# A change to a kernel

A Trainium2 kernel in raw Bass for eight cores. Each change is traced through the code before it is run; then its result is given, and at the end why.

## The inputs

The reference program's inputs, by name, type and shape, before any split over the cores:

~~~text
L0_attn_a_x: float32 [2, 2048, 256]
L0_attn_a_wq: float32 [256, 48]
L0_attn_a_wk: float32 [256, 48]
L0_attn_a_wv: float32 [256, 256]
L0_attn_a_wo: float32 [256, 256]
L0_attn_a_head_dirs: float32 [16, 3]
L0_attn_a_scale: float32 [1]
L0_attn_b_w_qkv: float32 [768, 256]
L0_attn_b_b_qkv: float32 [768]
L0_attn_b_w_out: float32 [256, 256]
L0_attn_b_b_out: float32 [256]
L0_ffn_router_w: float32 [256, 8]
L0_ffn_router_b: float32 [8]
L0_ffn_expert_w: float32 [8, 256, 256]
L0_ffn_expert_b: float32 [8, 256]
~~~

## The kernel

This version passes the check below. Parts that the changes do not touch are left out, as marked.

~~~python
from contextlib import ExitStack
import numpy as np
import concourse.bass as bass
from concourse import mybir
F32 = mybir.dt.float32
BF16 = mybir.dt.bfloat16
ALU = mybir.AluOpType
ACT = mybir.ActivationFunctionType
AX = mybir.AxisListType.X
ds = bass.ds
P = 128
N_CORES = 8
B, T, C, H = 2, 2048, 256, 16
HD = C // H
KC = C // P
NT = T // P
CH = 4
NCH = NT // CH
CW = CH * P
# ... lines 20 to 22 left out
OWN_TILES = OWN // P
CHUNK_STEPS = 3
LN_EPS = 1e-5
MASKED = -1e30
BANK = 512
A_TERMS = [(0, 0), (0, 1), (0, 2), (1, 0), (1, 1), (2, 0)]
A_D = 4
A_ROWS = A_D * len(A_TERMS)
# ... lines 31 to 33 left out
RING1, RING2 = 3, 3
# ... lines 35 to 37 left out
PAIRS = NT // 2
# ... lines 39 to 42 left out
    def __init__(self, eng, sem, base=0):
        self.eng, self.sem, self.base, self.n = eng, sem, base, 0
# ... lines 45 to 48 left out
def hybrid_kernel(nc, io):
    with ExitStack() as whole:
        def sb(name, shape, dt=F32, ctx=whole):
            return ctx.enter_context(nc.sbuf_tensor(name, shape, dt))
        def ps(name, shape, dt=F32, ctx=whole):
            return ctx.enter_context(nc.psum_tensor(name, shape, dt))
        VO = sb("VO", [P, H, NT, HD])
# ... lines 56 to 58 left out
        X = sb("X", [P, NT, C])
        own_out = X[:, CH:CH + OWN_TILES, :]
        parts_a = {s: nc.dram_tensor(f"parts_a_{s}", [H, len(A_TERMS), A_D, T], BF16).ap() for s in "qk"}
        parts_b = {s: nc.dram_tensor(f"parts_b_{s}", [H, 3, HD, T], BF16).ap() for s in "qk"}
# ... lines 63 to 65 left out
        def chunk_stats(link, n, scratch):
# ... lines 67 to 76 left out
            link(nc.vector.tensor_scalar(RS[:, ds(n * CH, CH)], meanvar[:, :, 1], LN_EPS, None, ALU.add))
        def normalise_tile(out, tile):
            return nc.vector.tensor_scalar(out, X[:, ds(tile, 1), :].rearrange("p a n -> p (a n)"),
                                           MEAN[:, ds(tile, 1)], RS[:, ds(tile, 1)], ALU.subtract, ALU.mult)
        def rstd_stage(name):
            with ExitStack() as ctx:
                rooted = ctx.enter_context(nc.semaphore(name + "_rooted"))
                with nc.Block() as block:
                    @block.scalar
                    def _(act):
                        nc.scalar.activation(RS[:], RS[:], ACT.Sqrt).then_inc(rooted, 1)
                    @block.vector
                    def _(dve):
                        dve.wait_ge(rooted, 1)
                        nc.vector.reciprocal(RS[:], RS[:])
        def buffers_a(ctx):
            q1 = [sb(f"aa_q1_{i}", [P, T], BF16, ctx=ctx) for i in range(2)]
            k1 = [sb(f"aa_k1_{i}", [P, T], BF16, ctx=ctx) for i in range(2)]
            q2 = [sb(f"aa_q2_{i}", [P, T], BF16, ctx=ctx) for i in range(2)]
            k2 = [sb(f"aa_k2_{i}", [P, T], BF16, ctx=ctx) for i in range(2)]
            vst = [sb(f"aa_vst{i}", [P, NT, 32], ctx=ctx) for i in range(2)]
            upper = sb("aa_upper", [P, BANK], ctx=ctx)
            identb = sb("aa_identb", [P, P], BF16, ctx=ctx)
            mparts = sb("aa_mparts", [P, P], BF16, ctx=ctx)
# ... lines 101 to 109 stand in the diff
                st = stats_scratch("pa", ctx)
                wqk = sb("pa_wqk", [P, KC, 112], ctx=ctx)
                wv = sb("pa_wv", [P, KC, C], ctx=ctx)
                spread = sb("pa_spread", [112, P], ctx=ctx)
                qscale = sb("pa_qscale", [P, 1], ctx=ctx)
                xn = sb("pa_xn", [P, CH, C], ctx=ctx)
                xnT = [sb(f"pa_xnT{i}", [P, KC, CW], ctx=ctx) for i in range(2)]
# ... lines 117 to 133 stand in the diff
                    def _(sp):
                        def load_rows(c):
                            sp.dma_start(X[:, c * CH:(c + 1) * CH, :],
                                         io["x"][c * CW:(c + 1) * CW].rearrange("(t p) c -> p t c", p=P)).then_inc(x_in[c], 16)
# ... lines 138 to 146 left out
                        sp.dma_start(own[:], io["own"]).then_inc(later_in, 16)
                        sp.dma_start(wo[:], io["wo"].rearrange("(k p) n -> p k n", p=P)).then_inc(later_in, 16)
                        sp.wait_ge(cleared, 1)
                        sp.dma_start(upper[:, BANK - P:], io["masks"][0]).then_inc(later_in, 16)
                        n_store = 2 * len(A_TERMS)
                        def store(c, which):
# ... lines 153 to 174 stand in the diff
                        for v in vst:
                            link(nc.gpsimd.memset(v[:], 0.0))
                            nc.gpsimd.memset(v[:, :, HD], 1.0)
                        nc.gpsimd.memset(mparts[:].bitcast(mybir.dt.uint32), 0)
                        nc.gpsimd.memset(zeros[:], 0.0)
                        nc.gpsimd.memset(rsum[:], 0.0)
                        pool.wait_ge(ident_in, 16)
                        nc.gpsimd.tensor_copy(identb[:], identf[:])
                    @block.vector
                    def _(dve):
# ... lines 185 to 187 left out
                        def normalise(n):
                            dve.wait_ge(rooted, n + 1)
                            scales = RS[:, ds(n * CH, CH)]
                            nc.vector.reciprocal(scales, scales).then_inc(scales_ready, 1)
                            dve.wait_ge(scales_ready, n + 1)
# ... lines 193 to 198 stand in the diff
                        for n in range(NCH):
                            if n + 1 < NCH:
# ... lines 201 to 216 stand in the diff
                            act.wait_ge(stat_steps, (n + 1) * CHUNK_STEPS)
                            scales = RS[:, ds(n * CH, CH)]
                            nc.scalar.activation(scales, scales, ACT.Sqrt).then_inc(rooted, 1)
                        def copy_turned(n, par):
                            act.wait_ge(transposed, n + 1)
                            nc.scalar.activation(xnT[par][:], psT[:], ACT.Copy).then_inc(xnT_ready, 1)
# ... lines 223 to 225 left out
                        root(1)
                        for n in range(NCH):
                            if n + 1 < NCH:
# ... lines 229 to 242 stand in the diff
                            pe.wait_ge(xnT_ready, n)
                            for t in range(CH):
                                pe.wait_ge(normed, n * CH + (t + 1))
# ... lines 246 to 251 stand in the diff
                        for n in range(NCH):
                            tokens = xnT[n % 2]
                            pe.wait_ge(xnT_ready, n + 1)
                            pe.wait_ge(q_taken, n)
                            for k in range(KC):
                                last = nc.tensor.matmul(psQ[0:112, :], wqk[:, k, :], tokens[:, k, :], start=(k == 0), stop=(k == KC - 1))
                            last.then_inc(q_ready, 1)
# ... lines 259 to 265 stand in the diff
                                for k in range(KC):
# ... lines 267 to 272 stand in the diff
            m0 = max(0, -(-(first_tile - strip) // CH))
            if m0 >= CH:
                return None
            moving = weights.rearrange("p (m j n) -> p m j n", j=CH, n=P)[:, m0:, strip, :]
# ... lines 277 to 283 stand in the diff
            first_unit = {i: n for n, (i, _, _) in reversed(list(enumerate(units2)))}
            last_unit = {i: n for n, (i, _, _) in enumerate(units2)}
            pt_bufs = 4
# ... lines 287 to 297 stand in the diff
                mrow = sb("aa_mrow", [3 * NT, P], BF16, ctx=ctx)
                u = sb("aa_u", [P, BANK], ctx=ctx)
                ps1 = [ps(f"aa_ps1_{i}", [P, BANK], ctx=ctx) for i in range(RING1)]
                ps2 = [ps(f"aa_ps2_{i}", [P, BANK], ctx=ctx) for i in range(RING2)]
                acc = ps("aa_acc", [P, BANK], ctx=ctx)
                psT = ps("aa_psT", [P, CH, P], ctx=ctx)
                psM = psT[:, 0, :].bitcast(BF16)[:, 0:P]
# ... lines 305 to 311 stand in the diff
                m_turned, m_row, m_in = sem("m_turned"), sem("m_row"), sem("m_in")
                v_copied, acc_copied = sem("v_copied"), sem("acc_copied")
                u_turned, normalised = sem("u_turned"), sem("normalised")
                summed, max_steps = sem("summed"), sem("max_steps")
                max_links, split_links = CH, 5
                def all_steps(eng, step):
                    for head in range(H):
                        step(head, head % 2, head // 2)
                def at_first(s):
                    return s == 0
                def has_head(s, n):
                    return s + n < H
# ... lines 324 to 338 stand in the diff
                        load(2, q1[0], k1[0], 0, in1[0])
                        load_max(0, 0)
                        def step(s, par, half):
                            if has_head(s, 3):
                                sp.wait_ge(ready1, n1 * (s + 2))
                                load(s + 3, q1[1 - par], k1[1 - par], 0, in1[1 - par])
                            if has_head(s, 1):
                                load_max(s + 1, 1 - par)
                            if has_head(s, 2):
                                sp.wait_ge(ready2, n2 * (s + 1))
                                load(s + 2, q2[par], k2[par], SIDE2, in2[par])
                        all_steps(sp, step)
                    @block.vector
                    def _(dve):
                        link = Linked(dve, exchanged)
                        def own_chunk_first(chunk, kept):
# ... lines 355 to 357 left out
                            for c in range(1, NCH):
                                mine = own[:, c:c + 1]
# ... lines 360 to 366 left out
                        def normalise(head):
                            dve.wait_ge(u_turned, head + 1)
                            nc.vector.reciprocal(rsum[:], u_view[:, :, :, HD]).then_inc(summed, 1)
                            dve.wait_ge(summed, head + 1)
                            nc.vector.tensor_tensor(head_out(head), u_view[:, :, :, 0:HD],
# ... lines 372 to 386 stand in the diff
                                steps(nc.vector.tensor_tensor(pmax[:, 0, CH * c:], pmax[:, 0, CH * c:], pmax[:, c, CH * c:], ALU.max))
                            dve.wait_ge(split, head * split_links)
                            steps(nc.vector.tensor_scalar(negmax[:], pmax[:, 0, :], -1.0, None, ALU.mult))
                        for head in range(H):
                            maxima(head)
# ... lines 392 to 396 left out
                        own_chunk_first(out_of(slice(0, H - 1)), kept_out[:, 0:H - 1, :])
                        normalise(H - 1)
                        dve.wait_ge(normalised, H)
                        own_chunk_first(out_of(slice(H - 1, H)), kept_out[:, H - 1:H, :])
                    @block.gpsimd
                    def _(pool):
# ... lines 403 to 409 left out
                        def copy_values(head, par):
                            src = VO[:, ds(head, 1), :, :].rearrange("p a t d -> p (a t) d")
                            nc.gpsimd.tensor_copy(vst[par][:, :, 0:HD], src).then_inc(v_copied, 1)
                        def split_max(head):
                            pool.wait_ge(max_steps, head * max_links + max_links)
                            pool.wait_ge(m_turned, head)
                            high, mid, low = (mparts[:, i * NT:(i + 1) * NT] for i in range(3))
# ... lines 417 to 424 left out
                        def step(s, par, half):
# ... lines 426 to 435 left out
                    def _(act):
                        def copy_acc(head):
                            act.wait_ge(pv_done, head * NT + NT)
                            act.wait_ge(u_turned, head)
                            nc.scalar.activation(u[:], acc[:], ACT.Copy).then_inc(acc_copied, 1)
                        def copy_max_row(head):
                            act.wait_ge(m_turned, head + 1)
                            act.wait_ge(m_in, head * 16)
                            nc.scalar.activation(mrow[:], psM[0:3 * NT, :], ACT.Copy).then_inc(m_row, 1)
                        copy_max_row(0)
                        def step(s, par, half):
                            for n, (i, c0, c1) in enumerate(units2):
# ... lines 448 to 454 left out
                                base = c1 - BANK
                                nc.scalar.activation(pt[i % pt_bufs][:, c0:c1], ps2[(s * n2 + n) % RING2][:, c0 - base:],
                                                     ACT.Exp).then_inc(exped, 1)
                        all_steps(act, step)
                        copy_acc(H - 1)
                    @block.tensor
                    def _(pe):
# ... lines 462 to 468 stand in the diff
                            nc.tensor.matmul(ps1[number % RING1][:, 0:c1 - c0], q1[head % 2][rows, i * P:(i + 1) * P], k1[head % 2][rows, c0:c1],
                                             start=True, stop=True).then_inc(ready1, 1)
                        def scores2(head, par, n, rows):
                            i, c0, c1 = units2[n]
                            number = head * n2 + n
                            if number >= RING2:
                                pe.wait_ge(exped, number - RING2 + 1)
                            nc.tensor.matmul(ps2[number % RING2][:, c0 - (c1 - BANK):], k2[par][rows, i * P:(i + 1) * P], q2[par][rows, c0:c1],
                                             start=True, stop=True).then_inc(ready2, 1)
                        def product(head, par, i):
# ... lines 479 to 484 left out
                            for j in range(CH):
                                mm = times_values(acc, j, vst[par][:, i, :], pt[i % pt_bufs][:], i, (i == 0, i == NT - CH + j))
# ... lines 487 to 492 left out
                                last = nc.tensor.transpose(psT[:, m, :], u[:, m * P:(m + 1) * P], identf[:])
                            last.then_inc(u_turned, 1)
                        def turn_max(head):
# ... lines 496 to 502 stand in the diff
                            scores1(number, whole)
                        def step(s, par, half):
                            pe.wait_ge(in2[par], half * 32 + 32)
                            pe.wait_ge(m_in, s * 16 + 16)
                            n, columns = min(ahead1 + s * n1, H * n1), 0
                            for m, (i, c0, c1) in enumerate(units2):
                                columns += c1 - c0
                                share = min(ahead1 + s * n1 + n1 * columns // sum(b - a for _, a, b in units2), H * n1)
                                scores2(s, par, m, half2 if n < H * n1 else whole)
# ... lines 512 to 536 left out
        def out_project_stage(name, w_name, b_name, load_next, n_chunks, w_early=None):
            with ExitStack() as ctx:
                def sem(n):
                    return ctx.enter_context(nc.semaphore(f"{name}_{n}"))
# ... lines 541 to 551 left out
                with nc.Block() as block:
                    @block.sync
                    def _(sp):
# ... lines 555 to 559 left out
                    if by_head:
                        @block.scalar
                        def _(act):
# ... lines 563 to 570 left out
                    def _(pe):
# ... lines 572 to 599 left out
                    def _(dve):
# ... lines 601 to 606 left out
                        def back(c):
# ... lines 608 to 612 left out
                            nc.vector.tensor_tensor(x_chunk, psY[c % 2][:], x_chunk, ALU.add).then_inc(added, 1)
# ... lines 614 to 622 left out
        def ffn_weights(name, ctx):
# ... lines 624 to 628 left out
            w_in = ctx.enter_context(nc.semaphore(f"{name}_w_in"))
            def load(sp):
                for k in range(KC):
                    sp.dma_start(ew[:, k, :, :], io["expert_w"][:, k * P:(k + 1) * P, :].rearrange("e p d -> p e d")).then_inc(w_in, 16)
                sp.dma_start(eb[:], io["expert_b"]).then_inc(w_in, 16)
                sp.dma_start(rw[:], io["router_w"].rearrange("(k p) n -> p k n", p=P)).then_inc(w_in, 16)
                sp.dma_start(rb[:], io["router_b"]).then_inc(w_in, 16)
                sp.dma_start(countdown[:], io["countdown"]).then_inc(w_in, 16)
            return (ew, eb, rw, rb, countdown, w_in), load
        def ffn_stage(name, weights, n_chunks, stats_after, load_next=None):
            ew, eb, rw, rb, countdown, w_in = weights
            HALF = NE // 2
            with ExitStack() as ctx:
                def sem(n):
                    return ctx.enter_context(nc.semaphore(f"{name}_{n}"))
# ... lines 644 to 671 left out
                with nc.Block() as block:
                    if load_next is not None:
                        @block.sync
                        def _(sp):
                            load_next(sp)
                    @block.scalar
                    def _(act):
                        def copy_turned(n, par):
                            act.wait_ge(turned, n + 1)
                            nc.scalar.activation(xnT[par][:], psT[:], ACT.Copy).then_inc(xnT_ready, 1)
                        def chunk(n, par, more):
# ... lines 683 to 685 left out
                            nc.scalar.activation(gateT[:], psG, ACT.Copy).then_inc(gateT_ready, 1)
# ... lines 687 to 692 left out
                    def _(pe):
# ... lines 694 to 700 left out
                        def expert_unit(n, par, u):
                            t, half = u // 2, u % 2
# ... lines 703 to 736 left out
                    def _(dve):
# ... lines 738 to 742 left out
                        def route(n):
# ... lines 744 to 747 left out
                            nc.vector.tensor_tensor(logit[:], logit[:], over_experts(top[:]), ALU.subtract).then_inc(shifted, 1)
# ... lines 749 to 759 left out
                        def chunk(n, more):
                            route(n)
                            link = Linked(dve, x_steps, n * x_links)
                            for u in range(units):
                                t, half = u // 2, u % 2
# ... lines 765 to 781 left out
        def project_b_weights(ctx):
            w = sb("pb_w", [P, KC, 3 * C], ctx=ctx)
            bias = sb("pb_bias", [P, 3 * C], ctx=ctx)
            w_in = ctx.enter_context(nc.semaphore("pb_w_in"))
            def load(sp):
                sp.dma_start(w[:], io["w_qkv"].rearrange("(k p) n -> p k n", p=P)).then_inc(w_in, 16)
                sp.dma_start(bias[:], io["b_qkv"]).then_inc(w_in, 16)
            return (w, bias, w_in), load
        def buffers_b(ctx):
# ... lines 791 to 795 left out
            vst = sb("ab_vst", [P, NT, 32], ctx=ctx)
            first_in = ctx.enter_context(nc.semaphore("ab_first_in"))
# ... lines 798 to 801 left out
        def load_q_stack(engine, q, head, cols, done):
            row = 0
            for part, terms in Q_RUNS:
                src = parts_b["q"][head:head + 1, part, :, cols].broadcast_to([terms, HD, cols.stop - cols.start])
                engine.dma_start(q[row:row + terms * HD, cols], src).then_inc(done, 16)
                row += terms * HD
        def load_k_stack(engine, k, head, cols, done):
            row = 0
            for terms in K_RUNS:
                src = parts_b["k"][head:head + 1, 0:terms, :, cols].rearrange("a e d t -> (a e d) t")
                engine.dma_start(k[row:row + terms * HD, cols], src).then_inc(done, 16)
                row += terms * HD
        def ffn_and_project_b_stage(ffn, proj, stacks_b):
            q0, k0, two, minus_one, per_right, vst, first_in = stacks_b
            ew, eb, rw, rb, countdown, f_in = ffn
            w, bias, w_in = proj
            PAIRS_E, HB = NE // 2, 2 * C // P
# ... lines 819 to 824 left out
            with ExitStack() as ctx:
                def sem(n):
                    return ctx.enter_context(nc.semaphore(f"fp_{n}"))
# ... lines 828 to 842 left out
                rest = sb("pb_rest", [P, HB, CW], ctx=ctx)
                part = [sb(f"pb_part{i}", [P, HB, CW], BF16, ctx=ctx) for i in range(3)]
# ... lines 845 to 858 left out
                high, mid, low, stored = sem("high"), sem("mid"), sem("low"), sem("stored")
                cleared = sem("cleared")
# ... lines 861 to 876 left out
                with nc.Block() as block:
                    @block.sync
                    def _(sp):
                        for r in range(NCH):
                            if r == NCH - 1:
                                sp.wait_ge(stored, r * n_stores * 16)
                                sp.wait_ge(cleared, 2)
                                most = slice(0, r * CW)
                                load_q_stack(sp, q0, 0, most, first_in)
                                load_k_stack(sp, k0, 0, most, first_in)
                            for i, made in enumerate((high, mid, low)):
                                for blk in range(HB):
                                    sp.wait_ge(made, HB * r + blk + 1)
                                    heads = (blk % 2) * (H // 2)
                                    dst = parts_b["qk"[2 * blk // HB]][heads:heads + H // 2, i, :, ds(r * CW, CW)]
                                    sp.dma_start(dst, part[i][:, blk, :]).then_inc(stored, 16)
                        sp.wait_ge(stored, NCH * n_stores * 16)
                        load_q_stack(sp, q0, 0, slice((NCH - 1) * CW, T), first_in)
                    @block.gpsimd
                    def _(pool):
# ... lines 897 to 901 left out
                        for r in range(NCH):
                            for blk in range(HB):
                                pool.wait_ge(mid, HB * r + blk + 1)
                                pool.wait_ge(stored, r * (n_stores * 16))
                                nc.gpsimd.tensor_tensor(part[2][:, blk, :], rest[:, blk, :], part[1][:, blk, :],
                                                        ALU.subtract).then_inc(low, 1)
                    @block.scalar
                    def _(act):
                        def copy_turned_f(n):
                            act.wait_ge(turnedF, n + 1)
                            nc.scalar.activation(xnTF[n % 2][:], psT[:], ACT.Copy).then_inc(xnTF_ready, 1)
                        def copy_turned_b(m):
                            act.wait_ge(turnedB, m + 1)
                            nc.scalar.activation(xnTB[:], psT[:], ACT.Copy).then_inc(xnTB_ready, 1)
# ... lines 916 to 927 left out
                        def high_part(r, blk):
                            this = r * W_UNITS + R_AT + blk
                            act.wait_ge(w_ready, this + 1)
                            act.wait_ge(stored, r * (n_stores * 16))
                            nc.scalar.activation(part[0][:, blk, :], psW[this % RING_W][:], ACT.Copy).then_inc(high, 1)
                        def mid_part(r, blk):
                            act.wait_ge(w_taken, r * W_UNITS + R_AT + blk + 1)
                            nc.scalar.activation(part[1][:, blk, :], rest[:, blk, :], ACT.Copy).then_inc(mid, 1)
                        copy_turned_f(0)
                        for n in range(NCH + 2):
# ... lines 938 to 959 left out
                            if n < NCH:
                                act.wait_ge(gates_turned, n + 1)
                                nc.scalar.activation(gateT[:], psG, ACT.Copy).then_inc(gateT_ready, 1)
# ... lines 963 to 969 left out
                        act.wait_ge(stored, NCH * n_stores * 16)
                        load_k_stack(act, k0, 0, slice((NCH - 1) * CW, T), first_in)
                    @block.tensor
                    def _(pe):
# ... lines 974 to 1090 left out
                    def _(dve):
# ... lines 1092 to 1104 left out
                        def shift_logits(n):
# ... lines 1106 to 1109 left out
                            nc.vector.tensor_tensor(logit[:], logit[:], over_experts(top[:]), ALU.subtract).then_inc(shifted, 1)
# ... lines 1111 to 1137 left out
                        def take_qk(m, t):
                            this = m * W_UNITS + QK_AT + t
                            dve.wait_ge(w_ready, this + 1)
                            nc.vector.tensor_tensor(qk[m % 2][:, t, :], psW[this % RING_W][:], bias[:, 0:2 * C], ALU.add).then_inc(w_taken, 1)
# ... lines 1142 to 1149 left out
                        def take_rest(r, blk):
                            this = r * W_UNITS + R_AT + blk
                            dve.wait_ge(high, r * HB + blk + 1)
                            if r > 0:
                                dve.wait_ge(low, (r - 1) * HB + blk + 1)
                            nc.vector.tensor_tensor(rest[:, blk, :], psW[this % RING_W][:], part[0][:, blk, :],
                                                    ALU.subtract).then_inc(w_taken, 1)
                        def sum_squares(m):
                            dve.wait_ge(unit_ready, 2 * m)
                            for j, group in enumerate(square_groups(m)):
                                dve.wait_ge(squared, m + j + 1)
                                tiles = square[:, group, :].rearrange("p t (h d) -> p (t h) d", d=HD)
                                nc.vector.tensor_reduce(norm[:, group.start * 2 * H:group.stop * 2 * H], tiles, AX, ALU.add).then_inc(summed, 1)
# ... lines 1163 to 1241 left out
        def attention_b_stage(stacks_b):
# ... lines 1243 to 1246 left out
            q0, k0, two, minus_one, per_right, vst, first_in = stacks_b
# ... lines 1248 to 1257 left out
            with ExitStack() as ctx:
                def sem(name):
                    return ctx.enter_context(nc.semaphore("ab_" + name))
# ... lines 1261 to 1266 left out
                rsum = sb("ab_rsum", [P, OWN_TILES], ctx=ctx)
# ... lines 1268 to 1276 left out
                cleared, stacks_in = sem("cleared"), [first_in, sem("stacks_in1")]
# ... lines 1278 to 1287 left out
                def number(head, kind, n):
# ... lines 1289 to 1298 left out
                with nc.Block() as block:
                    @block.sync
                    def _(sp):
                        def load(head):
                            load_q_stack(sp, qs[head % 2], head, slice(0, T), stacks_in[head % 2])
                            load_k_stack(sp, ks[head % 2], head, slice(0, T), stacks_in[head % 2])
                        sp.wait_ge(cleared, 2)
                        load(1)
                        for h in range(2, H):
                            sp.wait_ge(c_ready, number(h - 1, "cosines", 0))
                            load(h)
                    @block.tensor
                    def _(pe):
                        def unit(head, kind, n):
# ... lines 1313 to 1315 left out
                            for a in range(2):
# ... lines 1317 to 1320 left out
                                cols = ds(q0 + a * BANK, BANK)
# ... lines 1322 to 1378 left out
                    def _(dve):
                        def clip_cosines(head, p):
                            if head > 0:
                                dve.wait_ge(pv_done, (head - 1) * PAIRS + p + 1)
                            for n in range(p * per_pair, (p + 1) * per_pair):
                                dve.wait_ge(c_ready, number(head, "cosines", n) + 1)
# ... lines 1385 to 1387 left out
                        def pair_signs(head, p):
                            dve.wait_ge(c_taken, number(head, "cosines", (p + 1) * per_pair))
                            nc.vector.tensor_scalar(neg[:, 2 * p:2 * p + 2, :], f[:, 2 * p:2 * p + 2, :], 0.0, ONE8,
                                                    ALU.is_lt, ALU.mult).then_inc(neg_ready, 2)
                        def tangents(head, p):
                            dve.wait_ge(rooted, head * PAIRS + p + 1)
                            for n in range(p * per_pair, (p + 1) * per_pair):
                                dve.wait_ge(c_ready, number(head, "numerators", n) + 1)
# ... lines 1396 to 1544 left out
    for half in (0, 64):
# ... lines 1546 to 1552 left out
    row, col = np.indices((P, P))
    upper = np.where(col > row, MASKED, 0.0).astype(f)
# ... lines 1555 to 1568 left out
        own = np.zeros((P, NCH), np.int32)
# ... lines 1570 to 1585 left out
~~~

## The check

Each version is built for the chip and then run in the instruction-level simulator with its race detector on. The run must end, and the outputs must be finite and agree with the reference within bounds. A version can fail by a data race, a semaphore race, a deadlock, NaN or inf, wrong values, a read of memory that it has not written, or a refusal by the build. The simulator fills memory that was never written with NaN and refuses most reads of bytes that still belong to an earlier tile.

## Change 1, to the kernel above

~~~diff
--- before.py
+++ after.py
@@ -101,9 +101,18 @@
             zeros = sb("aa_zeros", [P, NT], ctx=ctx)
             rsum = sb("aa_rsum", [P, CH, CH], ctx=ctx)
             own = sb("aa_own", [P, NCH], mybir.dt.int32, ctx=ctx)
-            return q1, k1, q2, k2, vst, upper, identb, mparts, zeros, rsum, own
+            pmax = sb("aa_pmax", [P, CH, NT], ctx=ctx)
+            ready1, taken1 = ctx.enter_context(nc.semaphore("aa_ready1")), ctx.enter_context(nc.semaphore("aa_taken1"))
+            return q1, k1, q2, k2, vst, upper, identb, mparts, zeros, rsum, own, pmax, ready1, taken1
+        UNITS1 = [(i, c, min(c + BANK, (i + 1) * P)) for i in range(NT) for c in range(0, (i + 1) * P, BANK)]
+        N_EARLY = sum(i < NT - CH for i, _, _ in UNITS1)
+        def row_maximum(scores, i, c0, c1, upper, pmax):
+            most = pmax[:, c0 // BANK, i:i + 1]
+            if c1 == (i + 1) * P:
+                return nc.vector.tensor_tensor_reduce(scores, scores, upper[:, BANK - (c1 - c0):], 1.0, 2 * MASKED, ALU.add, ALU.max, most)
+            return nc.vector.tensor_reduce(most, scores, AX, ALU.max)
         def project_a_stage(buffers, wo):
-            q1, k1, q2, k2, vst, upper, identb, mparts, zeros, rsum, own = buffers
+            q1, k1, q2, k2, vst, upper, identb, mparts, zeros, rsum, own, pmax, ready1, taken1 = buffers
             with ExitStack() as ctx:
                 def sem(name):
                     return ctx.enter_context(nc.semaphore("pa_" + name))
@@ -117,17 +126,21 @@
                 qk3 = sb("pa_qk3", [112, CW], ctx=ctx)
                 z = sb("pa_z", [P, CW], ctx=ctx)
                 rest = sb("pa_rest", [P, CW], ctx=ctx)
-                part = [sb(f"pa_part{i}", [P, CW], BF16, ctx=ctx) for i in range(3)]
+                part = [[sb(f"pa_part{i}_{g}", [P, CW], BF16, ctx=ctx) for i in range(3)] for g in range(2)]
                 psT = ps("pa_psT", [P, KC, CW], ctx=ctx)
                 psV = ps("pa_psV", [P, CH, C], ctx=ctx)
                 psQ = ps("pa_psQ", [P, CW], ctx=ctx)
                 psZ = ps("pa_psZ", [P, CW], ctx=ctx)
+                psS = [ps(f"pa_psS{i}", [P, BANK], ctx=ctx) for i in range(2)]
+                first_in = [sem(f"first_in{c}") for c in range(NCH - 1)]
+                rows_of = [[n for n, (i, _, _) in enumerate(UNITS1) if i // CH == c] for c in range(NCH - 1)]
                 x_in = [sem(f"x_in{c}") for c in range(NCH)]
                 ident_in, weights_in, later_in = sem("ident_in"), sem("weights_in"), sem("later_in")
                 stat_steps, rooted, scales_ready = sem("stat_steps"), sem("rooted"), sem("scales_ready")
                 normed, transposed, xnT_ready = sem("normed"), sem("transposed"), sem("xnT_ready")
                 v_ready, v_taken, q_ready, q_taken = sem("v_ready"), sem("v_taken"), sem("q_ready"), sem("q_taken")
-                z_ready, z_taken, split, stored = sem("z_ready"), sem("z_taken"), sem("split"), sem("stored")
+                z_ready, z_taken, split = sem("z_ready"), sem("z_taken"), sem("split")
+                stored = [sem(f"stored{c}") for c in range(NCH)]
                 cleared = sem("cleared")
                 with nc.Block() as block:
                     @block.sync
@@ -153,22 +166,34 @@
                             for s, half in (("q", 0), ("k", 1)):
                                 for j, terms in enumerate(A_TERMS):
                                     if terms[half] == which:
-                                        src = part[which][64 * half:64 * half + 64, :]
-                                        sp.dma_start(parts_a[s][0:H, j, :, ds(c * CW, CW)], src).then_inc(stored, 16)
+                                        src = part[c % 2][which][64 * half:64 * half + 64, :]
+                                        sp.dma_start(parts_a[s][0:H, j, :, ds(c * CW, CW)], src).then_inc(stored[c], 16)
+                        def load_first_head(c):
+                            cols = ds(c * CW, CW)
+                            for side, dst in (("q", q1[0]), ("k", k1[0])):
+                                src = parts_a[side][0:1, :, :, cols].rearrange("a e r t -> (a e r) t")
+                                sp.dma_start(dst[0:A_ROWS, cols], src).then_inc(first_in[c], 16)
+                        sp.wait_ge(cleared, 3)
                         for c in range(0, NCH):
                             sp.wait_ge(z_taken, c * 3 + 2)
                             store(c, 0)
+                            if c > 0:
+                                sp.wait_ge(stored[c - 1], n_store * 16)
+                                load_first_head(c - 1)
                             sp.wait_ge(z_taken, c * 3 + 3)
                             store(c, 1)
                             sp.wait_ge(split, c * 3 + 3)
                             store(c, 2)
-                        sp.wait_ge(stored, NCH * n_store * 16)
+                        for c in range(NCH):
+                            sp.wait_ge(stored[c], n_store * 16)
                         sp.wait_ge(later_in, 48)
                     @block.gpsimd
                     def _(pool):
                         link = Linked(pool, cleared)
                         link(nc.gpsimd.memset(upper[:], 0.0))
-                        for stack in q1 + k1 + q2:
+                        for stack in (q1[0], k1[0]):
+                            link(nc.gpsimd.memset(stack[:].bitcast(mybir.dt.uint32), 0))
+                        for stack in (q1[1], k1[1], q2[0], q2[1]):
                             nc.gpsimd.memset(stack[:].bitcast(mybir.dt.uint32), 0)
                         for stack in k2:
                             nc.gpsimd.memset(stack[:], 1.0)
@@ -193,6 +218,12 @@
                             dve.wait_ge(transposed, n)
                             for t in range(CH):
                                 normalise_tile(xn[:, t, :], n * CH + t).then_inc(normed, 1)
+                        def maxima(c):
+                            dve.wait_ge(later_in, 48)
+                            for n in rows_of[c]:
+                                dve.wait_ge(ready1, n + 1)
+                                i, c0, c1 = UNITS1[n]
+                                row_maximum(psS[n % 2][:, 0:c1 - c0], i, c0, c1, upper, pmax).then_inc(taken1, 1)
                         statistics(0)
                         normalise(0)
                         statistics(1)
@@ -201,16 +232,20 @@
                                 normalise(n + 1)
                             dve.wait_ge(q_ready, n + 1)
                             nc.vector.tensor_copy(qk3[:], psQ[0:112, :]).then_inc(q_taken, 1)
+                            high, mid, low = part[n % 2]
+                            dve.wait_ge(z_taken, n * 3 + 2)
+                            nc.vector.tensor_tensor(rest[:], z[:], high[:], ALU.subtract).then_inc(split, 1)
                             dve.wait_ge(v_ready, n + 1)
                             for t in range(CH):
                                 dst = VO[:, :, n * CH + t, :]
                                 nc.vector.tensor_copy(dst, psV[:, t, :].rearrange("p (h d) -> p h d", h=H)).then_inc(v_taken, 1)
+                            dve.wait_ge(z_taken, n * 3 + 3)
+                            nc.vector.tensor_tensor(low[:], rest[:], mid[:], ALU.subtract).then_inc(split, 2)
                             if n + 2 < NCH:
                                 statistics(n + 2)
-                            dve.wait_ge(z_taken, n * 3 + 2)
-                            nc.vector.tensor_tensor(rest[:], z[:], part[0][:], ALU.subtract).then_inc(split, 1)
-                            dve.wait_ge(z_taken, n * 3 + 3)
-                            nc.vector.tensor_tensor(part[2][:], rest[:], part[1][:], ALU.subtract).then_inc(split, 2)
+                            if n >= 2:
+                                maxima(n - 2)
+                        maxima(NCH - 2)
                     @block.scalar
                     def _(act):
                         def root(n):
@@ -229,14 +264,18 @@
                                 act.wait_ge(v_ready, n)
                                 copy_turned(n + 1, (n + 1) % 2)
                             act.wait_ge(z_ready, n + 1)
-                            act.wait_ge(stored, n * (2 * len(A_TERMS) * 16))
+                            if n >= 1:
+                                act.wait_ge(split, n * 3 - 2)
                             nc.scalar.activation(z[:], psZ[:], ACT.Copy, scale=qscale[:]).then_inc(z_taken, 1)
+                            high, mid, _low = part[n % 2]
                             act.wait_ge(z_taken, n * 3 + 1)
-                            nc.scalar.activation(part[0][:], z[:], ACT.Copy).then_inc(z_taken, 1)
+                            if n >= 2:
+                                act.wait_ge(stored[n - 2], 2 * len(A_TERMS) * 16)
+                            nc.scalar.activation(high[:], z[:], ACT.Copy).then_inc(z_taken, 1)
+                            act.wait_ge(split, n * 3 + 1)
+                            nc.scalar.activation(mid[:], rest[:], ACT.Copy).then_inc(z_taken, 1)
                             if n + 2 < NCH:
                                 root(n + 2)
-                            act.wait_ge(split, n * 3 + 1)
-                            nc.scalar.activation(part[1][:], rest[:], ACT.Copy).then_inc(z_taken, 1)
                     @block.tensor
                     def _(pe):
                         def turn(n):
@@ -246,6 +285,14 @@
                                 for k in range(KC):
                                     last = nc.tensor.transpose(psT[:, k, t * P:(t + 1) * P], xn[:, t, k * P:(k + 1) * P], identf[:])
                             last.then_inc(transposed, 1)
+                        def scores(c):
+                            pe.wait_ge(first_in[c], 32)
+                            for n in rows_of[c]:
+                                if n >= 2:
+                                    pe.wait_ge(taken1, n - 1)
+                                i, c0, c1 = UNITS1[n]
+                                nc.tensor.matmul(psS[n % 2][:, 0:c1 - c0], q1[0][:, i * P:(i + 1) * P], k1[0][:, c0:c1],
+                                                 start=True, stop=True).then_inc(ready1, 1)
                         pe.wait_ge(ident_in, 16)
                         turn(0)
                         pe.wait_ge(weights_in, 64)
@@ -259,7 +306,8 @@
                             if n + 1 < NCH:
                                 turn(n + 1)
                             pe.wait_ge(q_taken, n + 1)
-                            pe.wait_ge(z_taken, n * 3)
+                            if n >= 1:
+                                pe.wait_ge(z_taken, n * 3 - 2)
                             nc.tensor.matmul(psZ[:], spread[:], qk3[:], start=True, stop=True).then_inc(z_ready, 1)
                             pe.wait_ge(v_taken, n * CH)
                             for t in range(CH):
@@ -267,6 +315,9 @@
                                     last = nc.tensor.matmul(psV[:, t, :], tokens[:, k, t * P:(t + 1) * P], wv[:, k, :],
                                                             start=(k == 0), stop=(k == KC - 1))
                             last.then_inc(v_ready, 1)
+                            if n >= 2:
+                                scores(n - 2)
+                        scores(NCH - 2)
         def head_out(head):
             return VO[:, ds(head, 1), :, :].rearrange("p a (m j) d -> p (a m) j d", j=CH)
         def times_values(acc, strip, values, weights, first_tile, stop):
@@ -277,7 +328,7 @@
             return nc.tensor.matmul(acc[32 * strip:32 * strip + 32, m0 * P:BANK], values, moving,
                                     start=stop[0], stop=stop[1], skip_group_check=True)
         def attention_a_stage(buffers):
-            units1 = [(i, c, min(c + BANK, (i + 1) * P)) for i in range(NT) for c in range(0, (i + 1) * P, BANK)]
+            units1 = UNITS1
             units2 = [(i, max(i * P, c), c + BANK) for i in range(NT) for c in range(0, T, BANK) if c + BANK > i * P]
             n1, n2 = len(units1), len(units2)
             ahead1 = n1 + n1 // 2
@@ -287,11 +338,10 @@
             with ExitStack() as ctx:
                 def sem(name):
                     return ctx.enter_context(nc.semaphore("aa_" + name))
-                q1, k1, q2, k2, vst, upper, identb, mparts, zeros, rsum, own = buffers
+                q1, k1, q2, k2, vst, upper, identb, mparts, zeros, rsum, own, pmax, ready1, taken1 = buffers
                 kept_rows = sb("aa_kept_rows", [P, CH * C], ctx=ctx)
                 kept_out = sb("aa_kept_out", [P, H, CH * HD], ctx=ctx)
                 pt = [sb(f"aa_pt{i}", [P, T], ctx=ctx) for i in range(pt_bufs)]
-                pmax = sb("aa_pmax", [P, CH, NT], ctx=ctx)
                 negmax = sb("aa_negmax", [P, NT], ctx=ctx)
                 mrest = sb("aa_mrest", [P, NT], ctx=ctx)
                 word = sb("aa_word", [P, 1], ctx=ctx)
@@ -305,7 +355,6 @@
                 u_view = psT[:].rearrange("p m (j e) -> p m j e", j=CH)
                 causal, exchanged = sem("causal"), sem("exchanged")
                 in1, in2 = [sem("in1_0"), sem("in1_1")], [sem("in2_0"), sem("in2_1")]
-                ready1, taken1 = sem("ready1"), sem("taken1")
                 ready2, exped = sem("ready2"), sem("exped")
                 pv_done = sem("pv_done")
                 split = sem("split")
@@ -324,15 +373,15 @@
                 with nc.Block() as block:
                     @block.sync
                     def _(sp):
-                        def load(head, q, k, row, done):
+                        def load(head, q, k, row, done, cols=slice(0, T)):
                             for side, dst in (("q", q), ("k", k)):
-                                src = parts_a[side][ds(head, 1)].rearrange("a e r t -> (a e r) t")
-                                sp.dma_start(dst[row:row + A_ROWS, :], src).then_inc(done, 16)
+                                src = parts_a[side][head:head + 1, :, :, cols].rearrange("a e r t -> (a e r) t")
+                                sp.dma_start(dst[row:row + A_ROWS, cols], src).then_inc(done, 16)
                         def load_max(head, par):
                             sp.wait_ge(m_row, head + 1)
                             sp.dma_start(q2[par][SIDE2 + A_ROWS:SIDE2 + A_K, :].rearrange("a (t n) -> a t n", n=P), mrow[:]).then_inc(m_in, 16)
-                        for g in range(2):
-                            load(g, q1[g], k1[g], 0, in1[g])
+                        load(0, q1[0], k1[0], 0, in1[0], slice((NCH - 1) * CW, T))
+                        load(1, q1[1], k1[1], 0, in1[1])
                         for g in range(2):
                             load(g, q2[g], k2[g], SIDE2, in2[g])
                         sp.wait_ge(ready1, n1)
@@ -372,15 +421,11 @@
                                                     rsum[:].unsqueeze(3).broadcast_to([P, CH, CH, HD]),
                                                     ALU.mult).then_inc(normalised, 1)
                         def maxima(head):
-                            for n, (i, c0, c1) in enumerate(units1):
+                            for n in range(N_EARLY if head == 0 else 0, n1):
+                                i, c0, c1 = units1[n]
                                 dve.wait_ge(ready1, head * n1 + (n + 1))
-                                scores, most = ps1[(head * n1 + n) % RING1][:, 0:c1 - c0], pmax[:, c0 // BANK, i:i + 1]
-                                if c1 == (i + 1) * P:
-                                    step = nc.vector.tensor_tensor_reduce(scores, scores, upper[:, BANK - (c1 - c0):],
-                                                                          1.0, 2 * MASKED, ALU.add, ALU.max, most)
-                                else:
-                                    step = nc.vector.tensor_reduce(most, scores, AX, ALU.max)
-                                step.then_inc(taken1, 1)
+                                scores = ps1[(head * n1 + n) % RING1][:, 0:c1 - c0]
+                                row_maximum(scores, i, c0, c1, upper, pmax).then_inc(taken1, 1)
                             dve.wait_ge(taken1, head * n1 + n1)
                             steps = Linked(dve, max_steps, head * max_links)
                             for c in range(1, CH):
@@ -462,7 +507,7 @@
                         def scores1(number, rows):
                             head, n = divmod(number, n1)
                             i, c0, c1 = units1[n]
-                            if n == 0:
+                            if n == 0 or number == N_EARLY:
                                 pe.wait_ge(in1[head % 2], head // 2 * 32 + 32)
                             if number >= RING1:
                                 pe.wait_ge(taken1, number - RING1 + 1)
@@ -496,7 +541,7 @@
                             pe.wait_ge(split, head * split_links + split_links)
                             nc.tensor.transpose(psM, mparts[:], identb[:]).then_inc(m_turned, 1)
                         half1, half2, whole = slice(0, HALF_ROWS), slice(SIDE2, SIDE2 + HALF_ROWS), slice(0, P)
-                        for number in range(n1 + NT // 2):
+                        for number in range(N_EARLY, n1 + NT // 2):
                             scores1(number, whole)
                         turn_max(0)
                         for number in range(n1 + NT // 2, ahead1):
~~~

### Trace

1. The diff, hunk by hunk.
 - Buffers: `pmax`, `ready1`, `taken1` move into `buffers_a`; `UNITS1`, `N_EARLY` and `row_maximum` are new.
 - project_a allocations: `part` becomes two sets; new PSUM `psS` (two banks), `first_in[c]`, `rows_of`; `stored` becomes one semaphore per chunk.
 - SP: stores per chunk, `load_first_head`, `sp.wait_ge(cleared, 3)`.
 - Pool: memsets of `q1[0]` and `k1[0]` are linked.
 - DVE: `maxima(c)` added; the two split subtractions move earlier.
 - ACT: waits on `split` and `stored[n - 2]`; `root` moves behind the mid copy.
 - PE: `scores(c)` added; the `psZ` wait becomes `n * 3 - 2`.
 - attention_a: `UNITS1` reused; head 0 starts at `N_EARLY`; the head 0 load covers only the last chunk's columns; `pmax` and the two semaphores come from outside.

2. Unit counts. Tile i has i//4 + 1 units, so the four chunks have 4, 8, 12 and 16: numbers 0–3, 4–11, 12–23, 24–39. `N_EARLY` = 24, n1 = 40. `rows_of` has three contiguous lists covering 0–23, so unit numbers and semaphore values agree.

3. PSUM in project_a: `psT` is 2 × 512 fp32 = 2 banks, `psV` 4 × 256 = 2, `psQ` 1, `psZ` 1, `psS` 2. The sum is 8, exactly the eight banks the Trainium skill gives. Can another tensor be live from outside? attention_a already uses 3 + 3 + 1 + 1 = 8, so nothing outer holds a bank. SBUF growth is 3 × 512 × 2 = 3 KiB plus 256 bytes of `pmax` in project_a. The total cannot be formed from the printed lines.

4. `part` and `rest` reuse. High is written after `act.wait_ge(stored[n - 2], 192)`: 12 stores of 16, since each of q and k has six terms. That covers all three parts of the set, including low. DVE writes low with no wait on `stored`; is it ordered? It waits `z_taken` 3n+3, the mid copy, which ACT issues after the `stored[n - 2]` wait. Closed. `rest` at n is overwritten after `z_taken` 3n+2; mid of n−1 gave 3n. Low of n−1 is an earlier reader on DVE; for n = 1 and 2 DVE's wait on `scales_ready` in `normalise(n + 1)` covers that read, and for n = 3 its wait on `ready1` 3 in `maxima(0)` does, since PE issues unit 2 after `taken1` 1. Low reads the `rest` written on its own engine; mid's wait on `split` 3n+1 and DVE's wait on `z_taken` 3n+3 order that.

5. `z` and `psZ`. `z` at n is rewritten after `split` ≥ 3n−2. For n=1 that is 1, the first subtraction of chunk 0, which read `z`. The high copy of chunk 0 finished first, as that subtraction waited `z_taken` 2. For n=3, `split` ≥ 7 means chunk 2's first subtraction. `psZ` at n waits `z_taken` 3n−2: 1, 4, 7, the copy that emptied the bank. `qk3` is rewritten after DVE has waited for the previous chunk's high copy, hence for the matmul that read it. All values come from one engine's compute instructions per semaphore, so no wait can be met by a different increment.

6. Do the SP loads read stored data? At c=1: `sp.wait_ge(stored[0], 192)` then `load_first_head(0)`. Only chunk 0's DMAs increment `stored[0]`, so the full count means every byte landed, as the Trainium skill requires for a DMA that reads another's output. At c=3 chunk 2 is loaded. Chunk 3 is loaded in attention, after SP waits for every `stored[c]`. The columns being stored meanwhile are a different chunk's.

7. `q1[0]` and `k1[0]` bytes. The matmul takes all 128 rows. Rows 0–23 come from the DMA, the rest from the memset. Could the memset land after the DMA? The link order is `upper` 1, `q1[0]` 2, `k1[0]` 3; `vst` follows with 4 and 5. The body of `Linked` is left out; even its use on `vst`, followed by a write of column HD, needs each link to order the next instruction. SP waits for 3 before any such DMA. The load of `upper` still waits for 1, its own memset.

8. `scores(c)` on PE. `first_in[c]` ≥ 32 is both DMAs of the chunk; earlier k columns were waited for in earlier calls. Unit 2 waits `taken1` ≥ 1, the reader of unit 0 in slot 0; unit 4 waits 3, unit 23 waits 22, the reader of unit 21. Each is the same slot's previous user. The other slot is another bank, so PE and DVE do not meet in one bank. DMA of chunk c+1 writes columns that chunk c's matmuls do not read.

9. `maxima` on DVE. `later_in` 48 is all three DMAs, so mask and zero part of `upper` are there. `tensor_tensor_reduce` has one PSUM input, fp32 output to PSUM, and `upper` in SBUF; `tensor_reduce` reads one PSUM tensor. Both are legal for VectorE.

10. Deadlock? Iteration 0: PE Q(0), turn(1), Z(0), V(0). ACT needs transposed 2 and `z_ready` 1, makes z and high, DVE makes rest, ACT mid, DVE low then `statistics(2)`, ACT `root(2)`. ACT's root stands after mid, and DVE's statistics after low, which waits for that mid: no loop. Iteration 2: PE runs turn(3), Z(2), V(2), then `scores(0)`. That needs SP at c=1, which needs `z_taken` 5 and `stored[0]`, both from earlier chunks. DVE reaches `maxima(0)` after `v_ready` 3 and `z_taken` 9. ACT reaches 9 through transposed 4, given by turn(3) ahead of the scores, and `stored[0]`. Iteration 3: normalise was already done for chunk 3, and `scores(1)` needs SP at c=2, whose last waits are `z_taken` 9 and `split` 9. The tail `scores(2)` needs SP at c=3, `z_taken` 11, reached by ACT after `stored[1]`. DVE's tail `maxima(2)` matches PE's. No cycle.

11. Handover to attention. `ready1` and `taken1` both stand at 24. Unit 24 waits `in1[0]` 32, given by the two partial-column DMAs; `number == N_EARLY` supplies the wait that n == 0 used to. Its ring wait is `taken1` ≥ 22, already met; 26 needs 24, and 27 needs 25, the reader of unit 24 in the same slot 0. DVE starts at n=24 and waits 25. After unit 39 `taken1` is 40, as `head * n1 + n1` asks. Head 1 waits `in1[1]` 32; head 2 waits `in1[0]` 64, given by two more DMAs. SP's reload of `q1[0]` waits `ready1` 40, all head 0 units.

12. `pmax` for head 0: block c, tiles i ≥ 4c are read by the fold. Units 0–23 wrote tiles 0–11 and 24–39 write tiles 12–15, with the same index `c0 // BANK`. No unwritten cell is read. Head 1 overwrites after the fold on the same engine as in the old chain.

13. Weighing. The riskiest new access is the PE read of `q1[0]` columns in project_a, with rows from two writers; `sp.wait_ge(cleared, 3)`, `sp.wait_ge(stored[c - 1], n_store * 16)` and `pe.wait_ge(first_in[c], 32)` close it. The next is `psS` reuse, closed by `pe.wait_ge(taken1, n - 1)`. The remaining doubt is the SBUF total and left-out lines. The forecast is a pass.

Verdict before the run: it passes the check (chance of passing: 88 in 100).

### Result

The version passed the check. It also gave the right result on a Trainium2 chip.

## Why change 1 passed

A near version failed with a semaphore race:

~~~text
SemaphoreRace: SP (I-89) waits for semaphore $124 pa_stored >= 192, which can be met by SP (I-67) (incremented it to 16), SP (I-68) (incremented it to 32), SP (I-69) (incremented it to 48), SP (I-70) (incremented it to 64), SP (I-71) (incremented it to 80), SP (I-72) (incremented it to 96), SP (I-74) (incremented it to 112), SP (I-75) (incremented it to 128), SP (I-76) (incremented it to 144), SP (I-77) (incremented it to 160), SP (I-79) (incremented it to 176), SP (I-80) (incremented it to 192) and also by SP (I-74) (incremented it to 112), SP (I-75) (incremented it to 128), SP (I-76) (incremented it to 144), SP (I-77) (incremented it to 160), SP (I-79) (incremented it to 176), SP (I-80) (i [cut]
~~~

From that version to this one:

~~~diff
--- before.py
+++ after.py
@@ -133,5 +133,5 @@
                 psZ = ps("pa_psZ", [P, CW], ctx=ctx)
                 psS = [ps(f"pa_psS{i}", [P, BANK], ctx=ctx) for i in range(2)]
-                first_in = sem("first_in")
+                first_in = [sem(f"first_in{c}") for c in range(NCH - 1)]
                 rows_of = [[n for n, (i, _, _) in enumerate(UNITS1) if i // CH == c] for c in range(NCH - 1)]
                 x_in = [sem(f"x_in{c}") for c in range(NCH)]
@@ -140,5 +140,6 @@
                 normed, transposed, xnT_ready = sem("normed"), sem("transposed"), sem("xnT_ready")
                 v_ready, v_taken, q_ready, q_taken = sem("v_ready"), sem("v_taken"), sem("q_ready"), sem("q_taken")
-                z_ready, z_taken, split, stored = sem("z_ready"), sem("z_taken"), sem("split"), sem("stored")
+                z_ready, z_taken, split = sem("z_ready"), sem("z_taken"), sem("split")
+                stored = [sem(f"stored{c}") for c in range(NCH)]
                 cleared = sem("cleared")
                 with nc.Block() as block:
@@ -167,10 +168,10 @@
                                     if terms[half] == which:
                                         src = part[c % 2][which][64 * half:64 * half + 64, :]
-                                        sp.dma_start(parts_a[s][0:H, j, :, ds(c * CW, CW)], src).then_inc(stored, 16)
+                                        sp.dma_start(parts_a[s][0:H, j, :, ds(c * CW, CW)], src).then_inc(stored[c], 16)
                         def load_first_head(c):
                             cols = ds(c * CW, CW)
                             for side, dst in (("q", q1[0]), ("k", k1[0])):
                                 src = parts_a[side][0:1, :, :, cols].rearrange("a e r t -> (a e r) t")
-                                sp.dma_start(dst[0:A_ROWS, cols], src).then_inc(first_in, 16)
+                                sp.dma_start(dst[0:A_ROWS, cols], src).then_inc(first_in[c], 16)
                         sp.wait_ge(cleared, 3)
                         for c in range(0, NCH):
@@ -178,5 +179,5 @@
                             store(c, 0)
                             if c > 0:
-                                sp.wait_ge(stored, c * n_store * 16)
+                                sp.wait_ge(stored[c - 1], n_store * 16)
                                 load_first_head(c - 1)
                             sp.wait_ge(z_taken, c * 3 + 3)
@@ -184,5 +185,6 @@
                             sp.wait_ge(split, c * 3 + 3)
                             store(c, 2)
-                        sp.wait_ge(stored, NCH * n_store * 16)
+                        for c in range(NCH):
+                            sp.wait_ge(stored[c], n_store * 16)
                         sp.wait_ge(later_in, 48)
                     @block.gpsimd
@@ -269,5 +271,5 @@
                             act.wait_ge(z_taken, n * 3 + 1)
                             if n >= 2:
-                                act.wait_ge(stored, (n - 1) * (2 * len(A_TERMS) * 16))
+                                act.wait_ge(stored[n - 2], 2 * len(A_TERMS) * 16)
                             nc.scalar.activation(high[:], z[:], ACT.Copy).then_inc(z_taken, 1)
                             act.wait_ge(split, n * 3 + 1)
@@ -285,5 +287,5 @@
                             last.then_inc(transposed, 1)
                         def scores(c):
-                            pe.wait_ge(first_in, 32 * (c + 1))
+                            pe.wait_ge(first_in[c], 32)
                             for n in rows_of[c]:
                                 if n >= 2:
~~~

The place most easily broken is the mid-stream reload of head 0. SP stores chunk c from `part[c % 2]` and, before chunk c's stores are done, must know that all twelve stores of chunk c−1 have landed in `parts_a`. What keeps it right is one semaphore per chunk: `stored = [sem(f"stored{c}") for c in range(NCH)]` with `sp.wait_ge(stored[c - 1], n_store * 16)`.

In the near version one `stored` served all chunks. At c=1 `store(c, 0)` is issued before `sp.wait_ge(stored, c * n_store * 16)`. That store adds six DMAs, up to 96, while the wait asks for 192 = 12 × 16. The message shows this: `pa_stored >= 192` can be met by I-67 to I-80, and also by a set that omits I-67 to I-72. The other members are cut off; by the code they can only be chunk 1's first six stores, the only other DMAs on `stored` issued before that wait.

The rule is in the message and in the Trainium skill's DMA page: DMAs finish in no fixed order, and two in flight on one semaphore let a later one fill the count. In this version only chunk c−1's stores can raise the awaited semaphore, and its full count is awaited. The same split was made for `first_in`, with `pe.wait_ge(first_in[c], 32)`.

The trace in hindsight. The forecast was right. Step 6 decided it: "Only chunk 0's DMAs increment `stored[0]`", so 192 is the full count; step 4 did the same for `stored[n - 2]`.

Step 10 is loose: it names `z_taken` 9 and `split` 9 as SP's last waits at c=2, but these stand after the load that `scores(1)` needs, and that load waits for `z_taken` 8 and `stored[1]`. Recounted: 4, 8, 12 and 16 units, `N_EARLY` 24, n1 40; eight banks; 3 KiB of added `part`.

Step 7 rested on the left-out body of `Linked`, and step 3 on an SBUF total that could not be formed; the pass settles both for the build and the simulator. The result on the chip was also right. Step 8 gave only the 32 of `first_in[c]`, without saying why one semaphore for all chunks would not do.

To carry over. When a wait on DMA completions moves from the end of a loop into it, check whether later DMAs on the same semaphore, which it does not count, are ordered neither after that wait nor after the increments that it counts; if so, the count needs such an order, its own semaphore per group, or to take in those DMAs too.
